# Row-maximum search in the attention phase: packing of the diagonal chunks into full PSUM banks, with the chunk schedule and its first waits reworked

A Trainium2 kernel in raw Bass, reviewed for correctness before it was run.

## The reference

~~~python
import numpy as np
import jax
import jax.numpy as jnp
def _softmax(x, axis=-1):
    return jax.nn.softmax(x, axis=axis)
def _gelu(x):
    return jax.nn.gelu(x, approximate=True)
def _silu(x):
    return jax.nn.silu(x)
def _sigmoid(x):
    return jax.nn.sigmoid(x)
def _layernorm(x, axis=-1, eps=1e-05):
    m = jnp.mean(x, axis=axis, keepdims=True)
    v = jnp.var(x, axis=axis, keepdims=True)
    return (x - m) / jnp.sqrt(v + eps)
def _scatter_add(tgt, idx, src, axis=0):
    return tgt.at[idx].add(src)
def _segment_sum(src, seg, n):
    return jax.ops.segment_sum(src, seg, n)
kernel_name = 'mk_prb_d1_jaxref_r4_e6b66f'
def setup_inputs(seed: int=0):
    np.random.seed(seed)
    _w = jnp.asarray
    def _L0_attn_setup():
        import jax, jax.numpy as jnp
        import numpy as np
        N_HEAD = 16
        R = 8
        THRESHOLD = 0.1
        def _causal_attention(Q, K, V):
            D = Q.shape[-1]
            scores = jnp.einsum('bhqd,bhkd->bhqk', Q, K) / jnp.sqrt(jnp.asarray(D, Q.dtype))
            T = Q.shape[2]
            causal = jnp.tril(jnp.ones((T, T), dtype=bool))
            scores = jnp.where(causal, scores, jnp.asarray(-jnp.inf, scores.dtype))
            probs = jax.nn.softmax(scores, axis=-1)
            return jnp.einsum('bhqk,bhkd->bhqd', probs, V)
        key = jax.random.key(seed)
        k1, k2, k3 = jax.random.split(key, 3)
        B, T, C = (2, 512, 512)
        fused_dim = 3 * C
        x = jax.random.normal(k1, (B, T, C), dtype=jnp.float32)
        W_attn = jax.random.normal(k2, (fused_dim, C), dtype=jnp.float32) * (1.0 / np.sqrt(C))
        W_proj = jax.random.normal(k3, (C, C), dtype=jnp.float32) * (1.0 / np.sqrt(C))
        w_std = jnp.ones((N_HEAD,), dtype=jnp.float32) * 0.5
        w_rec = jnp.ones((N_HEAD,), dtype=jnp.float32) * 0.3
        return {'x': x, 'W_attn': W_attn, 'W_proj': W_proj, 'w_std': w_std, 'w_rec': w_rec}
    _L0_attn_in = _L0_attn_setup()
    def _L0_ffn_setup():
        import jax, jax.numpy as jnp
        import numpy as np
        B, S, H, I = (1, 64, 512, 1536)
        def _quantized_matmul(x, w, scale):
            wq = w.astype(jnp.float8_e4m3fn).astype(x.dtype)
            y = jnp.einsum('bsi,io->bso', x, wq)
            return y * scale
        key = jax.random.key(seed)
        ks = jax.random.split(key, 7)
        return {'x': jax.random.normal(ks[0], (B, S, H), dtype=jnp.float32), 'gate_w': jax.random.normal(ks[1], (H, I), dtype=jnp.float32) * 0.02, 'up_w': jax.random.normal(ks[2], (H, I), dtype=jnp.float32) * 0.02, 'down_w': jax.random.normal(ks[3], (I, H), dtype=jnp.float32) * 0.02, 'gate_scale': jax.random.uniform(ks[4], (I,), dtype=jnp.float32, minval=0.5, maxval=1.5), 'up_scale': jax.random.uniform(ks[5], (I,), dtype=jnp.float32, minval=0.5, maxval=1.5), 'down_scale': jax.random.uniform(ks[6], (H,), dtype=jnp.float32, minval=0.5, maxval=1.5)}
    _L0_ffn_in = _L0_ffn_setup()
    _d = {'L0_attn_x': _L0_attn_in['x'], 'L0_attn_W_attn': _L0_attn_in['W_attn'], 'L0_attn_W_proj': _L0_attn_in['W_proj'], 'L0_attn_w_std': _L0_attn_in['w_std'], 'L0_attn_w_rec': _L0_attn_in['w_rec'], 'L0_ffn_gate_w': _L0_ffn_in['gate_w'], 'L0_ffn_up_w': _L0_ffn_in['up_w'], 'L0_ffn_down_w': _L0_ffn_in['down_w'], 'L0_ffn_gate_scale': _L0_ffn_in['gate_scale'], 'L0_ffn_up_scale': _L0_ffn_in['up_scale'], 'L0_ffn_down_scale': _L0_ffn_in['down_scale']}
    _x0 = _d['L0_attn_x']
    _d['L0_attn_x'] = jax.random.normal(jax.random.fold_in(jax.random.key(seed), 1), (1, 4096, 512), dtype=_x0.dtype)
    del _x0
    return _d
def reference(L0_attn_x, L0_attn_W_attn, L0_attn_W_proj, L0_attn_w_std, L0_attn_w_rec, L0_ffn_gate_w, L0_ffn_up_w, L0_ffn_down_w, L0_ffn_gate_scale, L0_ffn_up_scale, L0_ffn_down_scale):
    def _L0_attn_ref(x, W_attn, W_proj, w_std, w_rec):
        import jax, jax.numpy as jnp
        import numpy as np
        N_HEAD = 16
        R = 8
        THRESHOLD = 0.1
        def _causal_attention(Q, K, V):
            D = Q.shape[-1]
            scores = jnp.einsum('bhqd,bhkd->bhqk', Q, K) / jnp.sqrt(jnp.asarray(D, Q.dtype))
            T = Q.shape[2]
            causal = jnp.tril(jnp.ones((T, T), dtype=bool))
            scores = jnp.where(causal, scores, jnp.asarray(-jnp.inf, scores.dtype))
            probs = jax.nn.softmax(scores, axis=-1)
            return jnp.einsum('bhqk,bhkd->bhqd', probs, V)
        B, T, C = x.shape
        H = N_HEAD
        head_dim = C // H
        D_std = head_dim - R
        q_std_end = H * D_std
        k_std_end = q_std_end + H * D_std
        v_end = k_std_end + C
        q_low_end = v_end + H * R
        fused = jnp.einsum('btc,fc->btf', x, W_attn)
        def split_heads(a, d):
            return a.reshape(B, T, H, d).transpose(0, 2, 1, 3)
        Q_std = split_heads(fused[..., :q_std_end], D_std)
        K_std = split_heads(fused[..., q_std_end:k_std_end], D_std)
        V = split_heads(fused[..., k_std_end:v_end], head_dim)
        Q_low = split_heads(fused[..., v_end:q_low_end], R)
        K_low = split_heads(fused[..., q_low_end:], R)
        use_ra = (w_rec > THRESHOLD).reshape(1, H, 1, 1)
        ws = jnp.sqrt(jnp.clip(w_std, 1e-08, None)).reshape(1, H, 1, 1)
        wr = jnp.sqrt(jnp.clip(w_rec, 1e-08, None)).reshape(1, H, 1, 1)
        Qf_low = jnp.where(use_ra, wr * K_low, ws * Q_low)
        Kf_low = jnp.where(use_ra, wr * Q_low, ws * K_low)
        Qf = jnp.concatenate([ws * Q_std, Qf_low], axis=-1)
        Kf = jnp.concatenate([ws * K_std, Kf_low], axis=-1)
        out = _causal_attention(Qf, Kf, V)
        out = out.transpose(0, 2, 1, 3).reshape(B, T, C)
        return jnp.einsum('btc,oc->bto', out, W_proj)
    def _L0_ffn_ref(x, gate_w, up_w, down_w, gate_scale, up_scale, down_scale):
        import jax, jax.numpy as jnp
        import numpy as np
        B, S, H, I = (1, 64, 512, 1536)
        def _quantized_matmul(x, w, scale):
            wq = w.astype(jnp.float8_e4m3fn).astype(x.dtype)
            y = jnp.einsum('bsi,io->bso', x, wq)
            return y * scale
        gate = jax.nn.silu(_quantized_matmul(x, gate_w, gate_scale))
        up = _quantized_matmul(x, up_w, up_scale)
        fuse = gate * up
        return _quantized_matmul(fuse, down_w, down_scale)
    x = L0_attn_x
    xn = _layernorm(x, axis=-1)
    x = x + _L0_attn_ref(xn, L0_attn_W_attn, L0_attn_W_proj, L0_attn_w_std, L0_attn_w_rec) + _L0_ffn_ref(xn, L0_ffn_gate_w, L0_ffn_up_w, L0_ffn_down_w, L0_ffn_gate_scale, L0_ffn_up_scale, L0_ffn_down_scale)
    return x
_drawn_inputs = setup_inputs
def setup_inputs(seed=0):
    import zlib
    import numpy as np
    out = dict(_drawn_inputs(seed))
    spreads = {'L0_attn_w_std': (0.5, 0.2), 'L0_attn_w_rec': (0.30000001192092896, 0.6)}
    factors = {}
    for name, (base, spread) in spreads.items():
        noise = np.random.default_rng([zlib.crc32(name.encode()), seed]).standard_normal(out[name].shape)
        drawn = base * np.exp(spread * noise) if base else spread * noise
        out[name] = jnp.asarray(drawn.astype(out[name].dtype))
    for name, factor in factors.items():
        out[name] = (out[name] * factor).astype(out[name].dtype)
    return out
~~~

## The kernel before

This version passed the check below.

Parts that the change does not touch are left out, as marked.

~~~python
import math
import concourse.bass as bass
from concourse import mybir
from contextlib import ExitStack
F32 = mybir.dt.float32
F16 = mybir.dt.float16
BF16 = mybir.dt.bfloat16
F8 = mybir.dt.float8e4
ALU = mybir.AluOpType
ACT = mybir.ActivationFunctionType
AX = mybir.AxisListType
P = 128
T = 4096
C = 512
H = 16
D = C // H
R = 8
DS = D - R
I = 1536
CC = C // P
IT = I // P
QT = 512
NT = T // QT
TB = QT // P
NB = T // P
ROWS = 3 * D
THRESHOLD = 0.1
EPS = 1e-5
MASKED = -1e30
LIFT = 18 * math.log(2.0) * math.sqrt(D)
EXP_SCALE = 1.0 / math.sqrt(D)
XN_SCALE = 256.0
W_TOP = 4096.0
FUSE_TOP = 32768.0
FP8_SLACK = 1.0625
NQK = 2 * CC
NACC = NQK + 2 * TB
NPRE = 3 * CC
PAIR_PARTS = ((0, 0), (0, 1), (1, 0))
def token_phase(nc, a, keep, scratch):
    with ExitStack() as ctx:
        sem = lambda name: ctx.enter_context(nc.semaphore(name))
        sb = lambda name, shape, dt: ctx.enter_context(nc.sbuf_tensor(name, shape, dt))
# ... lines 44 to 79 left out
        ps = [ctx.enter_context(nc.psum_tensor(f"tok_ps{n}", [P, QT], F32)) for n in range(8)]
# ... lines 81 to 180 left out
        def _(pool):
            for name in ("ident", "ident16", "mask_kq", "mask_qk"):
                nc.gpsimd.memset(keep[name][:, :], 0.0).then_inc(const_zero, 1)
            pool.wait_ge(const_zero, 4)
            for name in ("ident", "ident16"):
# ... lines 186 to 195 left out
            nc.gpsimd.partition_all_reduce(peak[:, 1, 0:3], peak[:, 0, 0:3], P,
                                           bass.bass_isa.ReduceOp.max).then_inc(peak_all, 1)
            def block_differences(t, c, first=False):
                n, m = CC + c, t * CC + c
                even, odd = (qk_part[:, n % 2, :, :].rearrange("p k (j two q) -> p k j two q", two=2, q=P)
# ... lines 201 to 211 left out
                if c % 2 == 0 and not (first and c == 0):
                    pool.wait_ge(kd_saved, t * 64 + c // 2 * 32)
                nc.gpsimd.tensor_tensor(high, wide, odd[:, 1, :, :], ALU.subtract).then_inc(kd_step, 1)
                pool.wait_ge(kd_step, t * (4 * CC) + (4 * c + 3))
                nc.gpsimd.tensor_tensor(wide, wide, odd[:, 1, :, :], ALU.subtract).then_inc(kd_step, 1)
                pool.wait_ge(kd_step, t * (4 * CC) + (4 * c + 4))
                nc.gpsimd.tensor_tensor(kd_part[:, 1, c % 2, :], kd_wide[:, :], kd_part[:, 0, c % 2, :],
# ... lines 219 to 232 left out
        def _(pe):
            def transposes(t, c):
# ... lines 235 to 239 left out
                for b in range(TB):
                    mm = nc.tensor.transpose(turn[c % 2][:, b * P:(b + 1) * P],
                                             xn[:, b, c * P:(c + 1) * P], keep["ident"][:, :])
                mm.then_inc(turned, 1)
            def tile(t, first=False, last=False):
                pe.wait_ge(xt_high, t * CC + CC)
                pe.wait_ge(xt_low, t * CC + CC)
                for n in range(NQK + TB):
# ... lines 248 to 255 left out
                    for c in range(CC):
                        for m, (wp, xp) in enumerate(PAIR_PARTS):
# ... lines 258 to 263 left out
                            else:
                                b = n - NQK
                                mm = nc.tensor.matmul(acc[n % 2][:, :],
                                                      xt_part[:, xp, c, b * P:(b + 1) * P],
                                                      w_v[:, wp, c, :], **edge)
                    mm.then_inc(acc_ready, 1)
                if first:
                    pe.wait_ge(wide_act, CC)
                    pe.wait_ge(wide_pool, CC)
                for i in range(IT):
                    for k in (0, 1):
                        if i >= 2:
                            pe.wait_ge(fuse_ready if k else silu_ready, t * IT + (i - 1))
                        for c in range(CC):
                            for part in (0, 1):
                                mm = nc.tensor.matmul(gu[k][i % 2][:, :],
# ... lines 280 to 282 left out
                                                      stop=(c == CC - 1 and part == 1))
                        mm.then_inc(up_ready if k else gate_ready, 1)
                if first:
                    pe.wait_ge(wide_act, NPRE // 2)
                    pe.wait_ge(wide_pool, NPRE // 2)
                for b in range(TB):
# ... lines 289 to 293 left out
                    for i in range(IT):
# ... lines 295 to 299 left out
                        for part in (0, 1):
                            mm = nc.tensor.matmul(acc[n % 2][:, :],
                                                  fuse_part[:, part, i, b * P:(b + 1) * P],
                                                  down[:, i, :], start=(i == 0 and part == 0),
                                                  stop=(i == IT - 1 and part == 1))
                    mm.then_inc(acc_ready, 1)
                    if not last:
                        for c in ((0, 1), (2,), (3,), ())[b]:
# ... lines 308 to 316 left out
        def _(act):
# ... lines 318 to 338 left out
            def turn_high(t, c):
                act.wait_ge(turned, t * CC + (c + 1))
                nc.scalar.activation(xt_part[:, 0, c, :], turn[c % 2][:, :], ACT.Copy)\
                    .then_inc(xt_high, 1)
            def tile(t, first=False, last=False):
                for n in range(NQK):
                    act.wait_ge(acc_ready, t * NACC + (n + 1))
# ... lines 346 to 409 left out
        def _(dve):
            steps = [0]
            def then_step(ins):
                steps[0] += 1
                ins.then_inc(step, 1)
                dve.wait_ge(step, steps[0])
            def refine_root(r, v, tmp):
# ... lines 417 to 446 left out
            def slab_peaks(n):
                dve.wait_ge(slab_in[n % 2], 16 * (n // 2 + 1))
                nc.vector.tensor_reduce(slab_max[:, n:n + 1], stage[:, n % 2, :], AX.X, ALU.max,
                                        apply_absolute_value=True).then_inc(slab_peak, 1)
            def tile(t, first=False, last=False):
                for n in range(NQK):
                    dve.wait_ge(high_ready, t * (NQK + TB) + (n + 1))
# ... lines 454 to 474 left out
                if first:
# ... lines 476 to 489 left out
                    then_step(nc.vector.tensor_scalar(down_scale[:, :], down_scale[:, :],
                                                      factor[:, 4:5], None, ALU.mult))
                    then_step(nc.vector.tensor_scalar(up_scale[:, :], gu_scale[:, 1, :], factor[:, 5:6],
                                                      1.0 / XN_SCALE, ALU.mult, ALU.mult))
# ... lines 494 to 520 left out
                for b in range(TB):
# ... lines 522 to 524 left out
                    dve.wait_ge(down_scaled, t * TB + (b + 1))
                    xb = keep["x"][:, bass.ds(t * TB + b, 1), :].rearrange("p b c -> p (b c)")
                    nc.vector.tensor_tensor(xb, xb, ffn_out[:, b % 2, :], ALU.add)
                    if not last:
                        for c in ((0, 1), (2,), (3,), ())[b]:
                            turn_low(t + 1, c)
            dve.wait_ge(small_in, 64)
            then_step(nc.vector.tensor_scalar(feat[:, 2:4, :], feat[:, 2:4, :], 1e-8, None, ALU.max))
            then_step(nc.vector.tensor_scalar(use_ra[:, 0, :], head_w[:, :], THRESHOLD, None, ALU.is_gt))
            then_step(nc.vector.tensor_scalar(use_ra[:, 1, :], use_ra[:, 0, :], -1.0, 1.0,
                                              ALU.mult, ALU.add))
            then_step(nc.vector.tensor_reduce(peak[:, 0, 5:7], gu_scale[:, :, :], AX.X, ALU.max,
                                              apply_absolute_value=True))
            tile_stats(0)
            variances(0, TB)
            for m in range(3):
                dve.wait_ge(raw_in[m], 16)
                ins = nc.vector.tensor_reduce(peak[:, 0, m:m + 1], raw[:, m, :, :]
                                              .rearrange("p c f -> p (c f)"), AX.X, ALU.max,
                                              apply_absolute_value=True)
            ins.then_inc(peak_ready, 1)
            low = [raw[:, m, :, :].rearrange("p c (h d) -> p c h d", h=H)[:, :, :, DS:D] for m in (0, 1)]
            for k, (m, u) in enumerate(((0, 1), (1, 0), (1, 1), (0, 0))):
                for c in range(CC):
                    ins = nc.vector.tensor_tensor(low_t[k][:, c, :, :], low[m][:, c, :, :],
                                                  use_ra[:, u, :].unsqueeze(2).broadcast_to([P, H, R]),
                                                  ALU.mult)
            then_step(ins)
            for m in (0, 1):
                for c in range(CC):
                    ins = nc.vector.tensor_tensor(low[m][:, c, :, :], low_t[2 * m][:, c, :, :],
                                                  low_t[2 * m + 1][:, c, :, :], ALU.add)
                ins.then_inc(swapped, 1)
            dve.wait_ge(swapped, 2)
            dve.wait_ge(peak_all, 1)
            then_step(nc.vector.reduce_max(factor[:, 6:7], peak[:, 1, 0:3], AX.X))
            then_step(nc.vector.tensor_scalar(factor[:, 6:7], factor[:, 6:7], 1e-30, 1.0 / W_TOP,
                                              ALU.max, ALU.mult))
            nc.vector.tensor_scalar(factor[:, 1:2], factor[:, 6:7], 1.0 / XN_SCALE, None, ALU.mult)
            then_step(nc.vector.reciprocal(factor[:, 0:1], factor[:, 6:7]))
            nc.vector.tensor_scalar(keep["v_scale"][:, 0:1], factor[:, 0:1], FUSE_TOP / (C * W_TOP), None,
                                    ALU.mult)
            nc.vector.tensor_scalar(keep["v_scale"][:, 1:2], factor[:, 6:7], C * W_TOP / FUSE_TOP, None,
                                    ALU.mult).then_inc(w_factor, 1)
            dve.wait_ge(root_ready, 1)
# ... lines 570 to 572 left out
            for m in range(3):
                dve.wait_ge(w_high, m + 1)
                high, lowp = ((w_qk[:, m, 0, :, :], w_qk[:, m, 1, :, :]) if m < 2
                              else (w_v[:, 0, :, :], w_v[:, 1, :, :]))
                flat = lambda x: x.rearrange("p c f -> p (c f)")
                nc.vector.scalar_tensor_tensor(out=flat(lowp), in0=flat(raw[:, m, :, :]),
                                               scalar=factor[:, 0:1], in1=flat(high),
                                               op0=ALU.mult, op1=ALU.subtract).then_inc(w_split, 1)
                if m == 0:
                    for c in range(CC):
                        turn_low(0, c)
                    dve.wait_ge(feat_root, 1)
                    refine_root(feat[:, 5:7, :], feat[:, 2:4, :], feat_step[:, :, :])
                    then_step(nc.vector.tensor_scalar(feat[:, 1, :], feat[:, 3, :], THRESHOLD, None,
                                                      ALU.is_gt))
                    then_step(nc.vector.tensor_tensor(feat[:, 7, :], feat[:, 4, :], feat[:, 1, :],
                                                      ALU.mult))
                    then_step(nc.vector.tensor_tensor(feat[:, 6, :], feat[:, 6, :], feat[:, 7, :],
                                                      ALU.mult))
                    then_step(nc.vector.tensor_scalar(feat[:, 7, :], feat[:, 7, :], -1.0, 1.0,
                                                      ALU.mult, ALU.add))
                    then_step(nc.vector.tensor_tensor(feat[:, 5, :], feat[:, 5, :], feat[:, 7, :],
                                                      ALU.mult))
                    then_step(nc.vector.tensor_tensor(feat[:, 5, :], feat[:, 5, :], feat[:, 6, :],
                                                      ALU.add))
                    then_step(nc.vector.tensor_scalar(feat[:, 0, :], feat[:, 5, :], factor[:, 1:2], None,
                                                      ALU.mult))
                    nc.vector.tensor_scalar(gu_scale[:, 0, :], gu_scale[:, 0, :],
                                            1.0 / XN_SCALE, None, ALU.mult).then_inc(factors_ready, 1)
            tile(0, first=True)
            with dve.Fori(1, NT - 1) as t:
                tile(t)
            tile(NT - 1, last=True)
def score_pairs():
    pairs = []
    for i in range(NT):
        for j in range(0, TB * i, 2):
            pairs.append((i, [(j, 0, 0, QT, False), (j + 1, 0, QT, QT, False)]))
        j = TB * i
        pairs.append((i, [(j, 0, 0, QT, True), (j + 1, P, QT, QT - P, True)]))
        pairs.append((i, [(j + 2, 2 * P, 0, QT - 2 * P, True), (j + 3, 3 * P, 2 * P, QT - 3 * P, True)]))
    return pairs
PAIR_WIDTH = 2 * (QT // P)
def max_chunks():
    chunks = []
    for r in range(NB):
        paired = r // 2 * 2
        for j in range(0, paired, PAIR_WIDTH):
            chunks.append((r, j, min(PAIR_WIDTH, paired - j), True))
        chunks.append((r, paired, r + 1 - paired, False))
    return chunks
PAIRS = score_pairs()
CHUNKS = max_chunks()
NPAIR = len(PAIRS)
NIT = 2 * NPAIR
NCHUNK = len(CHUNKS)
PAIRED = [c for c in range(NCHUNK) if CHUNKS[c][3]]
NPAIRED = len(PAIRED)
paired_before = lambda c: sum(1 for p in PAIRED if p < c)
MAXIMA = NB // PAIR_WIDTH + 1
FIRST_SLOT = 4
LAST_SLOT = NPAIR - 6
PV_LAG = 2
OUT_LAG = 1
NP_BUF = 4
PACE = 2.3
LOADS = 9 * 16
RING = 3
HALF = H // 2
LAST_IT = HALF - 1
def width_of(n):
    return sum(st[3] for st in PAIRS[n % NPAIR][1])
def chunk_slots():
    span = [width_of(n) if FIRST_SLOT <= n < LAST_SLOT else 0 for n in range(NPAIR)]
    total, done, slot, slots = sum(width for _, _, width, _ in CHUNKS), 0, FIRST_SLOT, []
    for _, _, width, _ in CHUNKS:
        while (done + width / 2) * sum(span) >= total * sum(span[:slot + 1]) and slot < LAST_SLOT - 1:
            slot += 1
        slots.append(slot)
        done += width
    return slots
CHUNK_SLOT = chunk_slots()
def chunks_at(slot):
    return [c for c in range(NCHUNK) if CHUNK_SLOT[c] == slot]
def in_last_head(n, last):
    return last and n >= NPAIR
def split_of(n, last=False):
    width = width_of(n)
    if in_last_head(n, last):
        return min(width, 512)
    searched = sum((CHUNKS[c][2] * P // (2 if CHUNKS[c][3] else 1)) + 100 for c in chunks_at(n % NPAIR))
    split = int((searched + width) / (1 + PACE)) // 32 * 32
    return width if width - split < 64 else split
def dve_before(n, last=False):
    return sum(1 for m in range(n) if width_of(m) > split_of(m, last))
NDVE = dve_before(NIT)
def tile_end(i):
    return (i + 1) * (i + 2) - 1
def tile_due(i):
    return tile_end(i) + 9 if i >= 0 else 0
def unit_slot(u):
    i, c = divmod(u, CC)
    return tile_due(i - 1) + (c + 1) * (tile_due(i) - tile_due(i - 1)) // CC
NUNIT = NT * CC
units_in = lambda slot: [u for u in range(NUNIT) if unit_slot(u) == slot]
pieces_in = lambda slot: [(i, slot - tile_due(i) - 3) for i in range(NT) if 0 <= slot - tile_due(i) - 3 < TB]
TAIL = tile_due(NT - 1) + 3 + TB + 1
def attention_phase(nc, a, keep, scratch, out):
    with ExitStack() as ctx:
        sem = lambda name: ctx.enter_context(nc.semaphore(name))
        sb = lambda name, shape, dt: ctx.enter_context(nc.sbuf_tensor(name, shape, dt))
        q_sb = [sb(f"q_sb{k}", [P, T], F16) for k in (0, 1)]
        k_sb = [sb(f"k_sb{k}", [P, T], F16) for k in (0, 1)]
        v_sb = [sb(f"v_sb{k}", [P, NB, P], BF16) for k in (0, 1)]
        probs = sb("probs", [P, NP_BUF, 2 * QT], F32)
        probs_low = sb("probs_low", [P, NP_BUF, 2 * QT], F16)
        out_sb = sb("out_sb", [P, 2, QT], F32)
        kd_sb = [sb(f"kd_sb{k}", [P, T // 2], F16) for k in (0, 1)]
        ticket = sb("ticket", [1, 4], F32)
        row_max = sb("row_max", [P, NB, MAXIMA], F32)
        excess = sb("excess", [P, 2, QT], F32)
        head_max = sb("head_max", [P, NB], F32)
        shift = sb("shift", [NB, P], F16)
        w_raw = probs[:, :, :].rearrange("p b q -> p (b q)")[:, 0:CC * C]
        w_proj = sb("w_proj_sb", [P, 2, CC, C], F16)
        w_peak = sb("w_peak", [P, 2], F32)
        w_factor = sb("w_factor", [P, 3], F32)
        parts = sb("parts", [P, RING, 4, QT], F32)
        attn = sb("attn", [P, 2, QT], F32)
        attn_part = sb("attn_part", [P, 2, 2, CC, QT], F16)
        scores = [ctx.enter_context(nc.psum_tensor(f"scores{n}", [P, 2 * QT], F32)) for n in (0, 1)]
        search = [ctx.enter_context(nc.psum_tensor(f"search{n}", [P, QT], F32)) for n in (0, 1)]
        out_ps = [ctx.enter_context(nc.psum_tensor(f"out_ps{n}", [P, QT], F32)) for n in (0, 1)]
        probs_high = probs[:, :, :].rearrange("p b q -> p (b q)").bitcast(BF16)\
            .rearrange("p (b q two) -> p b q two", b=NP_BUF, two=2)
        filled = sem("filled")
        qk_loaded = [sem("qk_loaded0"), sem("qk_loaded1")]
        v_loaded = [sem("v_loaded0"), sem("v_loaded1")]
        shift_loaded = [sem("shift_loaded0"), sem("shift_loaded1")]
        scores_ready = sem("scores_ready")
        exp_done = sem("exp_done")
        low_pool = sem("low_pool")
        low_dve = sem("low_dve")
        pv_done = sem("pv_done")
        out_copied = sem("out_copied")
        out_saved = [sem("out_saved0"), sem("out_saved1")]
        diff_ready = sem("diff_ready")
        search_ready = sem("search_ready")
        excess_ready = sem("excess_ready")
        search_used = sem("search_used")
        max_ready = sem("max_ready")
        max_turned = sem("max_turned")
        shift_ready = sem("shift_ready")
        w_in = sem("w_in")
        peak_ready = sem("peak_ready")
        peak_all = sem("peak_all")
        w_step = sem("w_step")
        w_high = sem("w_high")
        w_split = sem("w_split")
        parts_in = [sem(f"parts_in{k}") for k in range(RING)]
        parts_added = sem("parts_added")
        out_step = sem("out_step")
        attn_ready = sem("attn_ready")
        attn_high = sem("attn_high")
        attn_low = sem("attn_low")
        proj_ready = sem("proj_ready")
        y_ready = sem("y_ready")
        y_saved = sem("y_saved")
        block = ctx.enter_context(nc.Block())
        def banks_of(base, c):
            if base is first and c % 2 == 1:
                return scores[0][:, 0:QT], scores[0][:, QT:2 * QT]
            return search[0], search[1]
        def pe_search_diff(pe, base, b, c):
            r, j, blocks, _ = CHUNKS[c]
            if base is not first:
                pe.wait_ge(excess_ready, base["paired"] + paired_before(c))
            elif paired_before(c - 1) > 0:
                pe.wait_ge(excess_ready, paired_before(c - 1))
            width = blocks * P // 2
            nc.tensor.matmul(banks_of(base, c)[0][:, 0:width], q_sb[b][0:ROWS, r * P:(r + 1) * P],
                             kd_sb[b][0:ROWS, j * P // 2:j * P // 2 + width], start=True, stop=True)\
                .then_inc(diff_ready, 1)
        def pe_search(pe, base, b, c):
            r, j, blocks, paired = CHUNKS[c]
            bank = banks_of(base, c)[1]
            if c == 0:
                pe.wait_ge(qk_loaded[b], base["loads"][b])
                if base is not first:
                    pe.wait_ge(shift_ready, base["head"])
            if base is not first:
                pe.wait_ge(search_used, base["chunk"] + c)
            elif c >= 2:
                pe.wait_ge(search_used, c - 1)
            keys = k_sb[b][0:ROWS, j * P:(j + blocks) * P]
            if paired:
                keys = keys.rearrange("p (j two q) -> p j two q", two=2, q=P)[:, :, 1, :]
                width = blocks * P // 2
                out = bank[:, 0:width].rearrange("p (j q) -> p j q", q=P)
            else:
                width = blocks * P
                out = bank[:, 0:width]
            mm = nc.tensor.matmul(out, q_sb[b][0:ROWS, r * P:(r + 1) * P], keys, start=True, stop=paired)
            if not paired:
                mm = nc.tensor.matmul(bank[:, width - P:width], keep["ident16"][:, :],
                                      keep["mask_qk"][:, :], start=False, stop=True)
            mm.then_inc(search_ready, 1)
        def act_search(act, base, c):
            width, n = CHUNKS[c][2] * P // 2, paired_before(c)
            act.wait_ge(diff_ready, base["paired"] + (n + 1))
            if n >= 2:
                act.wait_ge(search_used, base["chunk"] + (PAIRED[n - 2] + 1))
            elif base is not first:
                act.wait_ge(search_used, base["chunk"] - (NCHUNK - PAIRED[n - 2] - 1))
            nc.scalar.activation(excess[:, n % 2, 0:width], banks_of(base, c)[0][:, 0:width], ACT.Relu)\
                .then_inc(excess_ready, 1)
        def dve_search(dve, base, c):
            r, j, blocks, paired = CHUNKS[c]
            bank = banks_of(base, c)[1]
            dve.wait_ge(search_ready, base["chunk"] + (c + 1))
            if paired:
                width, n = blocks * P // 2, paired_before(c)
                dve.wait_ge(excess_ready, base["paired"] + (n + 1))
                nc.vector.memset(ticket[:, n % 4:n % 4 + 1], 0.0)
                ins = nc.vector.tensor_tensor_reduce(excess[:, n % 2, 0:width], excess[:, n % 2, 0:width],
                                                     bank[:, 0:width], 1.0, MASKED, ALU.add, ALU.max,
                                                     row_max[:, r, j // PAIR_WIDTH:j // PAIR_WIDTH + 1])
            else:
                ins = nc.vector.reduce_max(row_max[:, r, MAXIMA - 1:MAXIMA], bank[:, 0:blocks * P], AX.X)
            ins.then_inc(search_used, 1)
        def dve_max(dve, base):
            dve.wait_ge(search_used, base["chunk"] + NCHUNK)
            nc.vector.reduce_max(head_max[:, :], row_max[:, :, :], AX.X).then_inc(max_ready, 1)
        def pe_turn(pe, base):
            pe.wait_ge(max_ready, base["head"] + 1)
            nc.tensor.transpose(search[0][0:NB, 0:P], head_max[:, :], keep["ident"][:, :])\
                .then_inc(max_turned, 1)
        def dve_shift(dve, base, b):
            dve.wait_ge(max_turned, base["head"] + 1)
            dve.wait_ge(shift_loaded[1 - b], base["shifts"][1 - b])
            nc.vector.tensor_scalar(shift[:, :], search[0][0:NB, 0:P], -1.0, LIFT, ALU.mult, ALU.add)\
                .then_inc(shift_ready, 1)
        def sp_shift(sp, base, b):
            sp.wait_ge(shift_ready, base["head"] + 1)
            sp.dma_start(q_sb[b][ROWS:ROWS + 1, :],
                         shift[:, :]).then_inc(shift_loaded[b], 16)
        def sp_load(sp, head, b):
            rows = bass.ds(head * D, D)
            for at, part in ((0, 0), (1, 0), (2, 1)):
                sp.dma_start(q_sb[b][at * D:(at + 1) * D, :], scratch["qk"][0, part, rows, :])\
                    .then_inc(qk_loaded[b], 16)
            for at, part in ((0, 0), (1, 1), (2, 0)):
                sp.dma_start(k_sb[b][at * D:(at + 1) * D, :], scratch["qk"][1, part, rows, :])\
                    .then_inc(qk_loaded[b], 16)
                sp.dma_start(kd_sb[b][at * D:(at + 1) * D, :], scratch["kd"][part, rows, :])\
                    .then_inc(qk_loaded[b], 16)
        def sp_load_v(sp, head, b):
            sp.dma_start(v_sb[b][:, :, :], scratch["v"].rearrange("(n p) h m -> p n h m", p=P)
                         [:, :, bass.ds(head, 1), :].rearrange("p n h m -> p n (h m)"))\
                .then_inc(v_loaded[b], 16)
        def search_base(it, s):
            b = 1 - s
            return {"chunk": it * (2 * NCHUNK) + (s + 1) * NCHUNK,
                    "paired": (it * 2 + (s + 1)) * NPAIRED, "head": it * 2 + (s + 1),
                    "loads": {b: it * LOADS + (1 if s == 0 else 2) * LOADS},
                    "shifts": {s: it * 16 + 16}}
        first = {"chunk": 0, "paired": 0, "head": 0, "loads": {0: LOADS}, "shifts": {1: 0}}
        @block.gpsimd
        def _(pool):
            for b in (0, 1):
                nc.gpsimd.memset(k_sb[b][ROWS:ROWS + 1, :], 1.0).then_inc(filled, 1)
                pool.wait_ge(filled, b + 1)
            nc.gpsimd.memset(row_max[:, :, :], MASKED).then_inc(filled, 1)
            pool.wait_ge(peak_ready, 1)
            nc.gpsimd.partition_all_reduce(w_peak[:, 1:2], w_peak[:, 0:1], P,
                                           bass.bass_isa.ReduceOp.max).then_inc(peak_all, 1)
            def low_part(it, n, last=False):
                pool.wait_ge(exp_done, it * NIT + (n + 1))
                pool.wait_ge(pv_done, it * NIT + (n + 1))
                width = split_of(n, last)
                nc.gpsimd.tensor_tensor(probs_low[:, n % NP_BUF, 0:width], probs[:, n % NP_BUF, 0:width],
                                        probs_high[:, n % NP_BUF, 0:width, 1], ALU.subtract)\
                    .then_inc(low_pool, 1)
            with pool.Fori(0, LAST_IT) as it:
                for n in range(NIT):
                    low_part(it, n)
            for n in range(NPAIR):
                low_part(LAST_IT, n, last=True)
            for slot in range(TAIL):
                if slot < NPAIR:
                    low_part(LAST_IT, NPAIR + slot, last=True)
                for u in units_in(slot + 1):
                    pool.wait_ge(parts_in[u % RING], 16 * (u // RING + 1))
                    nc.gpsimd.tensor_tensor(parts[:, u % RING, 0, :], parts[:, u % RING, 0, :],
                                            parts[:, u % RING, 1, :], ALU.add).then_inc(parts_added, 1)
        @block.tensor
        def _(pe):
            pe.sem_inc(pv_done, NP_BUF)
            pe.wait_ge(filled, 3)
            for c in range(NCHUNK):
                if CHUNKS[c][3]:
                    pe_search_diff(pe, first, 0, c)
                pe_search(pe, first, 0, c)
            pe_turn(pe, first)
            def score_pair(it, n):
                head, k = divmod(n, NPAIR)
                s = head % 2
                if k == 0:
# ... lines 881 to 883 left out
                i, steps = PAIRS[k]
                for j, q0, col, width, diag in steps:
                    out = scores[n % 2][:, col:col + width]
                    mm = nc.tensor.matmul(out, k_sb[s][0:ROWS + 1, j * P:(j + 1) * P],
                                          q_sb[s][0:ROWS + 1, i * QT + q0:(i + 1) * QT],
                                          start=True, stop=not diag)
                    if diag:
                        mm = nc.tensor.matmul(out[:, 0:P], keep["ident16"][:, :],
                                              keep["mask_kq"][:, :], start=False, stop=True)
                mm.then_inc(scores_ready, 1)
            def product_step(it, n, x, last=False):
                head, k = divmod(n, NPAIR)
                s = head % 2
                i, steps = PAIRS[k]
                tile = head * NT + i
                j, q0, col, width, _ = steps[x]
                if x == 0:
                    if k == 0:
# ... lines 902 to 907 left out
                for part in (0, 1):
                    rhs = (probs_high[:, n % NP_BUF, col:col + width, 1] if part == 0
                           else probs_low[:, n % NP_BUF, col:col + width])
                    mm = nc.tensor.matmul(out_ps[tile % 2][:, q0:QT], v_sb[s][:, j, :], rhs,
                                          start=(j == 0 and part == 0),
                                          stop=(j == TB * (i + 1) - 1 and part == 1))
                if x == len(steps) - 1:
                    mm.then_inc(pv_done, 1)
            def slot(it, n, last=False):
                if n + 1 < NIT or not last:
                    score_pair(it, n + 1)
                head, k = divmod(n, NPAIR)
                base = search_base(it, head) if head < 2 and not (last and head == 1) else None
                work = list(chunks_at(k)) if base else []
                halves = [(c, half) for c in work for half in (0, 1) if half or CHUNKS[c][3]]
                first_few, middle = (len(halves) + 1) // 3, (2 * len(halves) + 2) // 3
                for x, some in enumerate((halves[:first_few], halves[first_few:middle], halves[middle:])):
                    for c, half in some:
                        (pe_search if half else pe_search_diff)(pe, base, 1 - head, c)
                    if x < 2 and n >= PV_LAG:
                        product_step(it, n - PV_LAG, x, last)
                if base and k == LAST_SLOT:
                    pe_turn(pe, base)
            score_pair(0, 0)
            for n in range(PV_LAG):
                slot(0, n)
            with pe.Fori(0, LAST_IT) as it:
                for n in range(PV_LAG, NIT + PV_LAG):
# ... lines 936 to 938 left out
            for n in range(NPAIR, NPAIR + TAIL):
# ... lines 940 to 944 left out
                for i, b in pieces_in(n - NPAIR):
# ... lines 946 to 952 left out
                    for c in range(CC):
                        for p, (ap, wp) in enumerate(PAIR_PARTS):
                            mm = nc.tensor.matmul(search[m % 2][:, :],
                                                  attn_part[:, i % 2, ap, c, b * P:(b + 1) * P],
                                                  w_proj[:, wp, c, :], start=(c == 0 and p == 0),
                                                  stop=(c == CC - 1 and p == 2))
                    mm.then_inc(proj_ready, 1)
        @block.vector
        def _(dve):
# ... lines 962 to 981 left out
            nc.vector.tensor_scalar(shift[:, :], search[0][0:NB, 0:P], -1.0, LIFT, ALU.mult, ALU.add)\
                .then_inc(shift_ready, 1)
            def slot(it, n, last=False):
                head, k = divmod(n, NPAIR)
                base = None if last and head == 1 else search_base(it, head)
# ... lines 987 to 1039 left out
        def _(act):
# ... lines 1041 to 1064 left out
            LAG = PV_LAG + OUT_LAG
            for n in range(LAG):
                exp_pair(0, n)
            def slot(it, n):
                for at, lo, hi in ((n - 1, 1, None), (n, 0, 1)):
                    head, k = divmod(at, NPAIR)
# ... lines 1071 to 1095 left out
        def _(sp):
# ... lines 1097 to 1107 left out
            def head(it, s, load):
                for i in range(NT):
                    if i == NT - 1:
                        sp_shift(sp, search_base(it, s), 1 - s)
                        if load:
                            sp.wait_ge(scores_ready, it * NIT + (s + 1) * NPAIR)
                            sp_load(sp, it * 2 + (s + 2), s)
                    store_output(it, s, i)
                if load:
                    sp.wait_ge(pv_done, it * NIT + ((s + 1) * NPAIR + NP_BUF))
                    sp_load_v(sp, it * 2 + (s + 2), s)
            def store_y(i):
                sp.wait_ge(y_ready, (i + 1) * TB)
                sp.dma_start(out[i * QT:(i + 1) * QT, :].rearrange("(b p) c -> p b c", p=P),
                             keep["x"][:, i * TB:(i + 1) * TB, :]).then_inc(y_saved, 16)
            with sp.Fori(0, LAST_IT) as it:
                for s in (0, 1):
# ... lines 1125 to 1145 left out
def build(nc, a, out):
    scratch = {
        "qk": nc.dram_tensor("qk_scratch", (2, 2, C, T), F16).ap(),
        "kd": nc.dram_tensor("kd_scratch", (2, C, T // 2), F16).ap(),
        "v": nc.dram_tensor("v_scratch", (T, H, P), BF16).ap(),
        "out": nc.dram_tensor("out_scratch", (4, C, T), F32).ap(),
    }
    with ExitStack() as ctx:
        sb = lambda c, name, shape, dt: c.enter_context(nc.sbuf_tensor(name, shape, dt))
# ... lines 1155 to 1164 left out
def kernel(**inputs):
# ... lines 1166 to 1192 left out
    args = {n: nc.dram_tensor(f"in_{n}", v.shape, _mybir.dt.from_np(v.dtype), kind="ExternalInput").ap()
            for n, v in data.items()}
    out = nc.dram_tensor("out", (T, C), F32, kind="ExternalOutput").ap()
# ... lines 1196 to 1199 left out
~~~

## The change

The row-maximum search used one small matmul group and one short VectorE reduction per row block for the keys at the diagonal. The change gathers these diagonal pieces, four single-block even rows or two double-block odd rows at a time, into one full 512-column PSUM bank and reduces them with a single instruction that writes several rows of `row_max`. This takes the chunk count per head from 104 to 84 and pays fewer fixed VectorE costs. Slot assignment and the Pool/VectorE split are reweighted for the new chunk shapes, and the head-start waits move to the paired search because chunk 0 is now a paired one.

~~~diff
--- before.py
+++ after.py
@@ -617,10 +617,13 @@
     chunks = []
     for r in range(NB):
         paired = r // 2 * 2
         for j in range(0, paired, PAIR_WIDTH):
-            chunks.append((r, j, min(PAIR_WIDTH, paired - j), True))
-        chunks.append((r, paired, r + 1 - paired, False))
+            chunks.append(([r], j, min(PAIR_WIDTH, paired - j), True))
+        if r % (2 * TB) == 2 * TB - 2:
+            chunks.append((list(range(r - 2 * TB + 2, r + 1, 2)), None, 1, False))
+        if r % TB == TB - 1:
+            chunks.append(([r - 2, r], None, 2, False))
     return chunks
 PAIRS = score_pairs()
 CHUNKS = max_chunks()
 NPAIR = len(PAIRS)
@@ -642,15 +645,16 @@
 LAST_IT = HALF - 1
 def width_of(n):
     return sum(st[3] for st in PAIRS[n % NPAIR][1])
 def chunk_slots():
+    blocks_of = lambda chunk: len(chunk[0]) * chunk[2]
     span = [width_of(n) if FIRST_SLOT <= n < LAST_SLOT else 0 for n in range(NPAIR)]
-    total, done, slot, slots = sum(width for _, _, width, _ in CHUNKS), 0, FIRST_SLOT, []
-    for _, _, width, _ in CHUNKS:
-        while (done + width / 2) * sum(span) >= total * sum(span[:slot + 1]) and slot < LAST_SLOT - 1:
+    total, done, slot, slots = sum(blocks_of(c) for c in CHUNKS), 0, FIRST_SLOT, []
+    for chunk in CHUNKS:
+        while (done + blocks_of(chunk) / 2) * sum(span) >= total * sum(span[:slot + 1]) and slot < LAST_SLOT - 1:
             slot += 1
         slots.append(slot)
-        done += width
+        done += blocks_of(chunk)
     return slots
 CHUNK_SLOT = chunk_slots()
 def chunks_at(slot):
     return [c for c in range(NCHUNK) if CHUNK_SLOT[c] == slot]
@@ -659,9 +663,9 @@
 def split_of(n, last=False):
     width = width_of(n)
     if in_last_head(n, last):
         return min(width, 512)
-    searched = sum((CHUNKS[c][2] * P // (2 if CHUNKS[c][3] else 1)) + 100 for c in chunks_at(n % NPAIR))
+    searched = sum((CHUNKS[c][2] * P // 2 if CHUNKS[c][3] else QT) + 100 for c in chunks_at(n % NPAIR))
     split = int((searched + width) / (1 + PACE)) // 32 * 32
     return width if width - split < 64 else split
 def dve_before(n, last=False):
     return sum(1 for m in range(n) if width_of(m) > split_of(m, last))
@@ -743,9 +747,13 @@
             if base is first and c % 2 == 1:
                 return scores[0][:, 0:QT], scores[0][:, QT:2 * QT]
             return search[0], search[1]
         def pe_search_diff(pe, base, b, c):
-            r, j, blocks, _ = CHUNKS[c]
+            (r,), j, blocks, _ = CHUNKS[c]
+            if c == 0:
+                pe.wait_ge(qk_loaded[b], base["loads"][b])
+                if base is not first:
+                    pe.wait_ge(shift_ready, base["head"])
             if base is not first:
                 pe.wait_ge(excess_ready, base["paired"] + paired_before(c))
             elif paired_before(c - 1) > 0:
                 pe.wait_ge(excess_ready, paired_before(c - 1))
@@ -753,30 +761,27 @@
             nc.tensor.matmul(banks_of(base, c)[0][:, 0:width], q_sb[b][0:ROWS, r * P:(r + 1) * P],
                              kd_sb[b][0:ROWS, j * P // 2:j * P // 2 + width], start=True, stop=True)\
                 .then_inc(diff_ready, 1)
         def pe_search(pe, base, b, c):
-            r, j, blocks, paired = CHUNKS[c]
+            rows, j, blocks, paired = CHUNKS[c]
             bank = banks_of(base, c)[1]
-            if c == 0:
-                pe.wait_ge(qk_loaded[b], base["loads"][b])
-                if base is not first:
-                    pe.wait_ge(shift_ready, base["head"])
             if base is not first:
                 pe.wait_ge(search_used, base["chunk"] + c)
             elif c >= 2:
                 pe.wait_ge(search_used, c - 1)
-            keys = k_sb[b][0:ROWS, j * P:(j + blocks) * P]
             if paired:
-                keys = keys.rearrange("p (j two q) -> p j two q", two=2, q=P)[:, :, 1, :]
-                width = blocks * P // 2
-                out = bank[:, 0:width].rearrange("p (j q) -> p j q", q=P)
+                (r,), width = rows, blocks * P // 2
+                odd = k_sb[b][0:ROWS, j * P:(j + blocks) * P]\
+                    .rearrange("p (j two q) -> p j two q", two=2, q=P)[:, :, 1, :]
+                mm = nc.tensor.matmul(bank[:, 0:width].rearrange("p (j q) -> p j q", q=P),
+                                      q_sb[b][0:ROWS, r * P:(r + 1) * P], odd, start=True, stop=True)
             else:
                 width = blocks * P
-                out = bank[:, 0:width]
-            mm = nc.tensor.matmul(out, q_sb[b][0:ROWS, r * P:(r + 1) * P], keys, start=True, stop=paired)
-            if not paired:
-                mm = nc.tensor.matmul(bank[:, width - P:width], keep["ident16"][:, :],
-                                      keep["mask_qk"][:, :], start=False, stop=True)
+                for x, r in enumerate(rows):
+                    nc.tensor.matmul(bank[:, x * width:(x + 1) * width], q_sb[b][0:ROWS, r * P:(r + 1) * P],
+                                     k_sb[b][0:ROWS, (r + 1) * P - width:(r + 1) * P], start=True, stop=False)
+                    mm = nc.tensor.matmul(bank[:, (x + 1) * width - P:(x + 1) * width], keep["ident16"][:, :],
+                                          keep["mask_qk"][:, :], start=False, stop=True)
             mm.then_inc(search_ready, 1)
         def act_search(act, base, c):
             width, n = CHUNKS[c][2] * P // 2, paired_before(c)
             act.wait_ge(diff_ready, base["paired"] + (n + 1))
@@ -786,20 +791,21 @@
                 act.wait_ge(search_used, base["chunk"] - (NCHUNK - PAIRED[n - 2] - 1))
             nc.scalar.activation(excess[:, n % 2, 0:width], banks_of(base, c)[0][:, 0:width], ACT.Relu)\
                 .then_inc(excess_ready, 1)
         def dve_search(dve, base, c):
-            r, j, blocks, paired = CHUNKS[c]
+            rows, j, blocks, paired = CHUNKS[c]
             bank = banks_of(base, c)[1]
             dve.wait_ge(search_ready, base["chunk"] + (c + 1))
             if paired:
                 width, n = blocks * P // 2, paired_before(c)
                 dve.wait_ge(excess_ready, base["paired"] + (n + 1))
                 nc.vector.memset(ticket[:, n % 4:n % 4 + 1], 0.0)
                 ins = nc.vector.tensor_tensor_reduce(excess[:, n % 2, 0:width], excess[:, n % 2, 0:width],
                                                      bank[:, 0:width], 1.0, MASKED, ALU.add, ALU.max,
-                                                     row_max[:, r, j // PAIR_WIDTH:j // PAIR_WIDTH + 1])
+                                                     row_max[:, rows[0], j // PAIR_WIDTH:j // PAIR_WIDTH + 1])
             else:
-                ins = nc.vector.reduce_max(row_max[:, r, MAXIMA - 1:MAXIMA], bank[:, 0:blocks * P], AX.X)
+                ins = nc.vector.reduce_max(row_max[:, rows[0]:rows[-1] + 1:2, MAXIMA - 1],
+                                           bank[:, :].rearrange("p (r q) -> p r q", q=blocks * P), AX.X)
             ins.then_inc(search_used, 1)
         def dve_max(dve, base):
             dve.wait_ge(search_used, base["chunk"] + NCHUNK)
             nc.vector.reduce_max(head_max[:, :], row_max[:, :, :], AX.X).then_inc(max_ready, 1)
~~~

## The check

The check is the build for the chip, then a run in the instruction-level simulator with its race detector on. The run must end, and the outputs must be finite and agree with the reference within bounds. The ways it can end:

A. it passes
B. a data race: two accesses to the same memory (SBUF, PSUM or DRAM) that nothing orders, a PSUM bank conflict among them
C. a semaphore race: a wait that different increments can meet, or an increment or clear that is not ordered with a wait and can change what the wait sees
D. deadlock or hang: instructions wait on each other for ever, whether the build finds the cycle, the simulator stops, or the run times out
E. NaN or inf turns up in an output or on the way
F. wrong values: finite, but they differ from the reference by more than the check allows
G. a read of memory that was never written or still holds another tile's data, or an access out of bounds
H. the build refuses the kernel: no space, an operand or instruction that the hardware rules do not allow, or a check of the builder such as low-precision accumulation
I. the chip stops the program with an error

## The review, before the run

**Chunk coverage.** `NB` is 32, `TB` is 4 and `PAIR_WIDTH` is 8.
- The paired chunks are unchanged: 8+16+24+24 = 72.
- Even diagonals are emitted at r = 6, 14, 22, 30 as `[r-6, r-4, r-2, r]`. Odd diagonals are emitted at r = 3, 7, …, 31 as `[r-2, r]`.
- That is 4+8 = 12 chunks, each row exactly once, so `NCHUNK` is 84. The block total stays 480+48 = 528.

**Key indices.** `k_sb[b][0:ROWS, (r + 1) * P - width:(r + 1) * P]` gives block r for width 128. For width 256 and odd r it gives blocks r-1 and r. These are the old ranges, and the mask still falls on the last 128 columns.

**PSUM accumulation.** Several `start=True` groups now share one bank.
- The Trainium skill's PSUM page says such a start clears the bank's written bits but not its data.
- Each mask matmul directly follows its own key matmul, before the next start, so it still finds its bits set. Finished columns keep their values.
- For odd rows, columns 0:128 never receive a `stop`. `score_pair` already has this shape: its last diagonal pair writes columns 0:256, masks only 0:128, then starts 256:384 in the same bank.
- Both kinds fill 4·128 = 2·256 = 512 columns, so the read of `bank[:, :]` touches nothing unwritten.

**Chunk 0 is now paired (row 2).**
- `pe_search_diff` therefore runs before `pe_search`, and the `qk_loaded` and `shift_ready` waits have moved there.
- The `shift_ready` wait protects `search[0]`, which `dve_shift` reads after `pe_turn`. The new first diff overwrites that bank only after the wait.
- No unpaired chunk can be first, since the first one is c = 2.

**Initial search.**
- c = 0 uses the `search` banks and c = 1 uses `scores[0]`. For both, `paired_before(c - 1)` is 0, so neither waits on excess.
- c = 2 waits for `search_used` ≥ 1, which frees `search[1]`.
- c = 3 waits for `excess_ready` ≥ 2, which covers the diff of c = 1 in `scores[0]`.
- ACT for n = 2 waits for `search_used` ≥ `PAIRED[0] + 1` = 1 before it reuses `excess[0]`.

**Later heads.**
- `NPAIRED` is 72, which is even, so `excess` parity carries across heads.
- `PAIRED[-2]` and `PAIRED[-1]` are 81 and 82. The waits become `base["chunk"] - 2` and `- 1`, the right completions in the previous head.
- Each chunk still makes one `search_ready` and one `search_used` increment, and `dve_max` waits for all 84.

**Slots and deadlock.**
- Slot 4 receives c0, c1 and c2 (mids 1, 3, 6 against about 8.03 blocks). Slot 5 receives c3.
- PE in slot 4 runs d0 s0, product, d1 s1, product, s2. d1 needs the excess of c0, which the visible ACT order takes first in its slot. The remaining chunks belong to the next ACT slot.
- The old schedule put five chunks in slot 4, so this is not denser. The slot bodies of ACT and VectorE are partly hidden but unchanged.

**Split.** The conditional in `searched` is parenthesised before `+ 100`. Slot 4 gives (1068+896)/3.3, rounded to 576 of 896. A split above the width returns the width. `dve_before` follows the same function.

**Reduction operands.** `row_max[:, rows[0]:rows[-1] + 1:2, MAXIMA - 1]` has shape [128, 4] or [128, 2] against [128, 4, 128] or [128, 2, 256]. `dve_max` already reduces [P, NB, MAXIMA] into [P, NB]. Column 4 is separate from paired columns 0 to 3, and unused cells keep the `MASKED` memset.

**Least trusted place.** The strided output of that `reduce_max` deserves the least trust.
- It needs stepped slicing to yield 4 elements from 0:7:2, as NumPy-like indexing does.
- For rows [1, 3] it writes flat cells 9 and 19. c = 1 wrote cell 15, which lies between them, and in the initial search no semaphore orders those two VectorE writes.
- The bytes are disjoint, so only a detector using bounding ranges could object.

**Numerics.** The maxima cover the same scores, so the shift is unchanged.

Chances: A 87%, B 4%, C 1%, D 2%, E 0.5%, F 2%, G 0.5%, H 2.5%, I 0.5%.

Forecast: A

## The result

The version passed the check.

## An earlier try

An earlier version of this change read memory that it had not written, or went out of bounds:

~~~text
RuntimeError: Attempt to read data for sbuf tensor kd_sb0 (id: 51) accessed memory that's potentially conflicting with
  - fuse_part (line 43, 
~~~

From that version to this one:

~~~diff
--- before.py
+++ after.py
@@ -743,33 +743,33 @@
         y_ready = sem("y_ready")
         y_saved = sem("y_saved")
         block = ctx.enter_context(nc.Block())
         def banks_of(base, c):
             if base is first and c % 2 == 1:
                 return scores[0][:, 0:QT], scores[0][:, QT:2 * QT]
             return search[0], search[1]
         def pe_search_diff(pe, base, b, c):
             (r,), j, blocks, _ = CHUNKS[c]
+            if c == 0:
+                pe.wait_ge(qk_loaded[b], base["loads"][b])
+                if base is not first:
+                    pe.wait_ge(shift_ready, base["head"])
             if base is not first:
                 pe.wait_ge(excess_ready, base["paired"] + paired_before(c))
             elif paired_before(c - 1) > 0:
                 pe.wait_ge(excess_ready, paired_before(c - 1))
             width = blocks * P // 2
             nc.tensor.matmul(banks_of(base, c)[0][:, 0:width], q_sb[b][0:ROWS, r * P:(r + 1) * P],
                              kd_sb[b][0:ROWS, j * P // 2:j * P // 2 + width], start=True, stop=True)\
                 .then_inc(diff_ready, 1)
         def pe_search(pe, base, b, c):
             rows, j, blocks, paired = CHUNKS[c]
             bank = banks_of(base, c)[1]
-            if c == 0:
-                pe.wait_ge(qk_loaded[b], base["loads"][b])
-                if base is not first:
-                    pe.wait_ge(shift_ready, base["head"])
             if base is not first:
                 pe.wait_ge(search_used, base["chunk"] + c)
             elif c >= 2:
                 pe.wait_ge(search_used, c - 1)
             if paired:
                 (r,), width = rows, blocks * P // 2
                 odd = k_sb[b][0:ROWS, j * P:(j + blocks) * P]\
                     .rearrange("p (j two q) -> p j two q", two=2, q=P)[:, :, 1, :]
                 mm = nc.tensor.matmul(bank[:, 0:width].rearrange("p (j q) -> p j q", q=P),
~~~

## Why

**The moved waits.** This is the one place where the printed runs separate two versions.

- Before the change, chunk 0 was `(0, 0, 1, False)`, an unpaired chunk. `pe_search` was therefore the first search code on the PE, and it held the `c == 0` waits.
- After the change, rows 0 and 1 append no chunk of their own, so chunk 0 is `([2], 0, 2, True)`. The initial loop calls `pe_search_diff(pe, first, 0, c)` and then `pe_search(pe, first, 0, c)`.
- The earlier try left the waits in `pe_search`. Its diff matmul read `kd_sb[b]` ahead of `pe.wait_ge(qk_loaded[b], base["loads"][b])`, and the tool named `kd_sb0` as `potentially conflicting with` `fuse_part`, a token-phase tensor.
- The message as printed names no instruction. The diff is the only printed matmul that reads `kd_sb`, and every later diff that reads `kd_sb0` follows the `pe_search` of chunk 0 in the initial search, which waited for its first load. The unguarded read is thus the first diff.
- In the version that passed, the waits stand at the top of `pe_search_diff`. The load count is complete: `sp_load` issues 3 + 3·2 = 9 DMAs of 16, which is `LOADS`. `pe_search` for chunk 0 follows on the same queue, so its `k_sb` read is covered too.

The moved `shift_ready` wait also puts `dve_shift`'s read of `search[0]` ahead of the next head's first diff into that bank. Whether anything else would order the two is not settled, because part of `score_pair` is left out.

**Several groups in one bank.** The Trainium skill's page "PSUM — Partial Sum Buffer" says that a starting matmul clears the written-bits of the whole bank in the quadrants it writes, and keeps the data.

- The new loop issues a key matmul with `start=True, stop=False` and then its mask with `start=False, stop=True`, row by row. Each mask finds its bits set and adds, and the next start leaves the finished values in place.
- By that page, if all key matmuls came first and the masks after, on a chip the masks of the earlier rows would find cleared bits and overwrite the scores (not run).

**Coverage and indices.**

- Even rows are packed at r = 6, 14, 22, 30 and odd rows at r = 3, 7, …, 31. That is 4 + 8 chunks, each row once, so `NCHUNK` is 72 + 12 = 84.
- The key slice `(r + 1) * P - width:(r + 1) * P` selects block r, or r-1 and r, as before.
- Both kinds fill 512 columns, so the reduction over `bank[:, :]` reads only written data.
- The output slices 0:7:2 and 1:4:2 give 4 and 2 rows. Without the `+ 1`, the last row would drop out (not run).

**Counts.**

- Each chunk still gives one `search_ready` and one `search_used`, and `dve_max` waits for all 84.
- `NPAIRED` stays 72, so the two `excess` buffers keep their parity over heads.
- `PAIRED[-2]` and `PAIRED[-1]` are 81 and 82, so the cross-head waits resolve to `base["chunk"]` minus 2 and minus 1.
- In the initial search, `excess_ready` ≥ `paired_before(c - 1)` covers every diff up to chunk c-2, and so the last one into that bank (chunk c-2 itself may be unpaired and make no diff, as c2 is for c4).

**Not settled.** The slot bodies of ACT and VectorE are partly left out, so freedom from deadlock under the new schedule rests on the run that ended, not on a full proof. No timing is shown, so whether fewer chunks make the kernel faster is open.

## On a chip

The packed banks depend on the written-bits behaving on silicon as in the simulator; the Trainium skill's PSUM page reports that behaviour as measured on trn2, including that the last-matmul flag has no observable effect. Nothing shown ran this kernel on a chip, so the speed gain is open.

## The review in hindsight

The forecast was right. The step that the printed runs bear on was "Chunk 0 is now paired (row 2)", with the conclusion that "`pe_search_diff` therefore runs before `pe_search`". That is the very point on which the earlier try broke, and the paragraph under The change names it too; the review placed it in the chunk list, at row 2. It also closed the opposite case: "No unpaired chunk can be first, since the first one is c = 2."

The treatment of that step has a gap. The review explained only what `shift_ready` protects. It did not say that `qk_loaded` now guards the diff's read of `kd_sb`, which is the access the earlier try lost. Reading the operands of the diff matmul would have shown it.

The PSUM paragraph and the cross-head counts were worked out with numbers and hold. The deadlock paragraph rests on a comparison with the old schedule. Chunk c2's `pe_search` waits for c1's `search_used`, and by the review's own account c1's excess falls to ACT's next slot. The review did not follow what that next slot waits on; the lines that would show it are left out.

The place it trusted least, the strided `reduce_max` output, drew no objection from the build or the race detector.

## What to carry to other kernels

When a change reorders or regroups work items, find which item is now first and which of its instructions runs first, then check that every wait tied to "item 0" stands before the first read or write that it has to guard. A guard placed in one helper does not cover the accesses of another helper that runs ahead of it. When several accumulation groups share a PSUM bank, finish each group before the next starting matmul, since that start clears the bits of the whole bank in the quadrants it writes.
